# A change to a kernel

A Trainium2 kernel in raw Bass. Each change is traced through the code before it is run; then its result is given, and at the end why.

## The inputs

From the reference program:

~~~python
kernel_name = 'mk_gnn_resnorm_d1_gnn_r8_6c7342'
_drawn_inputs = setup_inputs
def setup_inputs(seed: int=0):
    np.random.seed(seed)
    _w = jnp.asarray
    def _rec_inputs():
        import jax
        import jax.numpy as jnp
        _gk = jax.random.key(seed)
        x = -0.0005121 + 1.001 * jax.random.normal(jax.random.fold_in(_gk, 1), (12500, 64), jnp.float32)
        _s = jax.random.randint(jax.random.fold_in(_gk, 2), (100000,), 0, 12500, jnp.int32)
        _d = jax.random.randint(jax.random.fold_in(_gk, 3), (100000,), 0, 12500, jnp.int32)
        _loop = jnp.arange(12500, dtype=jnp.int32)
        src = jnp.concatenate([_s, _d, _loop])
        dst = jnp.concatenate([_d, _s, _loop])
        _o = jnp.argsort(dst, stable=True)
        src = src[_o]
        dst = dst[_o]
        edge_attr_32 = 0.000216709 + 1.00012 * jax.random.normal(jax.random.fold_in(_gk, 12), (212500, 32), jnp.float32)
        return (x, src, dst, edge_attr_32)
    x, src, dst, edge_attr_32 = _rec_inputs()
    def _L0_gnn_setup():
        import jax, jax.numpy as jnp
        import numpy as np
        N_NODES = 6250
        N_EDGES = 100000
        D_NODE = 64
        D_EDGE = 32
        D_HID = 128
        def _mlp(x, W1, b1, W2, b2):
            return jax.nn.relu(x @ W1 + b1) @ W2 + b2
        key = jax.random.key(seed)
        ks = jax.random.split(key, 12)
        inp = {'nodes': jax.random.normal(ks[0], (N_NODES, D_NODE), dtype=jnp.float32), 'row': jax.random.randint(ks[1], (N_EDGES,), 0, N_NODES, dtype=jnp.int32), 'col': jax.random.randint(ks[2], (N_EDGES,), 0, N_NODES, dtype=jnp.int32), 'edge_features': jax.random.normal(ks[3], (N_EDGES, D_EDGE), dtype=jnp.float32)}
        d_in_msg = 2 * D_NODE + D_EDGE
        inp['mW1'] = jax.random.normal(ks[4], (d_in_msg, D_HID), dtype=jnp.float32) / np.sqrt(d_in_msg)
        inp['mb1'] = jnp.zeros((D_HID,), dtype=jnp.float32)
        inp['mW2'] = jax.random.normal(ks[5], (D_HID, D_NODE), dtype=jnp.float32) / np.sqrt(D_HID)
        inp['mb2'] = jnp.zeros((D_NODE,), dtype=jnp.float32)
        d_in_upd = 2 * D_NODE
        inp['uW1'] = jax.random.normal(ks[6], (d_in_upd, D_HID), dtype=jnp.float32) / np.sqrt(d_in_upd)
        inp['ub1'] = jnp.zeros((D_HID,), dtype=jnp.float32)
        inp['uW2'] = jax.random.normal(ks[7], (D_HID, D_NODE), dtype=jnp.float32) / np.sqrt(D_HID)
        inp['ub2'] = jnp.zeros((D_NODE,), dtype=jnp.float32)
        return inp
    _L0_gnn_all = _L0_gnn_setup()
    _L0_gnn_in = {k: v for k, v in _L0_gnn_all.items() if k in ('mW1', 'mb1', 'mW2', 'mb2', 'uW1', 'ub1', 'uW2', 'ub2')}
    del _L0_gnn_all
    return {'x': x, 'src': src, 'dst': dst, 'edge_attr_32': edge_attr_32, 'L0_gnn_mW1': _L0_gnn_in['mW1'], 'L0_gnn_mb1': _L0_gnn_in['mb1'], 'L0_gnn_mW2': _L0_gnn_in['mW2'], 'L0_gnn_mb2': _L0_gnn_in['mb2'], 'L0_gnn_uW1': _L0_gnn_in['uW1'], 'L0_gnn_ub1': _L0_gnn_in['ub1'], 'L0_gnn_uW2': _L0_gnn_in['uW2'], 'L0_gnn_ub2': _L0_gnn_in['ub2']}
def setup_inputs(seed=0):
    import zlib
    import numpy as np
    out = dict(_drawn_inputs(seed))
    spreads = {'L0_gnn_mb1': (0.0, 0.1),
     'L0_gnn_mb2': (0.0, 0.1),
     'L0_gnn_ub1': (0.0, 0.437),
     'L0_gnn_ub2': (0.0, 0.358)}
    factors = {}
    for name, (base, spread) in spreads.items():
        noise = np.random.default_rng([zlib.crc32(name.encode()), seed]).standard_normal(out[name].shape)
        drawn = base * np.exp(spread * noise) if base else spread * noise
        out[name] = jnp.asarray(drawn.astype(out[name].dtype))
    for name, factor in factors.items():
        out[name] = (out[name] * factor).astype(out[name].dtype)
    return out
~~~

## The kernel

This version passes the check below. Parts that the changes do not touch are left out, as marked.

~~~python
from contextlib import ExitStack
import concourse.bass as bass
from concourse import mybir
F32 = mybir.dt.float32
I32 = mybir.dt.int32
ALU = mybir.AluOpType
ACT = mybir.ActivationFunctionType
AX_X = mybir.AxisListType.X
P = 128
N, E = 12500, 212500
D, DE, H = 64, 32, 128
EPS = 1e-5
TILES = 4
GE = TILES * P
NG = -(-E // GE)
TAIL = E - (NG - 1) * GE
RING = 6
ITERS = NG // RING
REST = NG - ITERS * RING
RE = E - ITERS * RING * GE
ET = -(-E // P)
WIN = P - DE
WMAX = N - WIN
NC = 192
NP = NC // 2
CHUNKS = N // NC
LAST = (N - CHUNKS * NC) // 2
LAG = 7
XC = 4 * P
XN = N // XC
XLAST = (N - XN * XC) // 4
XR = 4
XI = XN // XR
GR = H + 1
SUM_ROWS = -(-(N + P) // P) * P
assert REST == 2 and XN == XI * XR and TAIL < P and RING % 2 == 0 and XR % 2 == 0 and 0 < LAST <= NP
assert N == 2 * (CHUNKS * NP + LAST) and N == 4 * (XN * P + XLAST) and CHUNKS > ITERS - LAG
def gnn_kernel(nc, x, xT, srcT, dst, dstT, edgeT, mW1, mb1, mW2T, mb2, uW1, ub1, uW2, ub2, out):
    table_src = nc.dram_tensor("table_src", (N, H), F32, kind="Internal").ap()
    table_dst = nc.dram_tensor("table_dst", (N, H), F32, kind="Internal").ap()
    starts_d = nc.dram_tensor("starts_d", (NG, 1), F32, kind="Internal").ap()
    sums_d = nc.dram_tensor("sums_d", (SUM_ROWS, GR), F32, kind="Internal").ap()
    with ExitStack() as ctx:
        def sb(name, shape, dt=F32):
            return ctx.enter_context(nc.sbuf_tensor(name, shape, dt))
        def pb(name, shape):
            return ctx.enter_context(nc.psum_tensor(name, shape, F32))
        def sem(name):
            return ctx.enter_context(nc.semaphore(name))
        agg = sb("agg", [P, N])
        xdeg = sb("xdeg", [P, N])
        dst_i = sb("dst_i", [P, NG * TILES], I32)
# ... lines 53 to 63 left out
        iota = sb("iota", [P, WIN])
        ones = sb("ones", [P, P])
        w_src = sb("w_src", [D, H])
        w_dst = sb("w_dst", [D + 1, H])
        mw2t = sb("mw2t", [D, H])
        mb2c = sb("mb2c", [D, D + 1])
        uw1b = sb("uw1b", [D, H])
# ... lines 71 to 73 left out
        uw2 = sb("uw2", [H, D])
        ub2b = sb("ub2b", [P, 2, D])
        eps = sb("eps", [P, 1])
        xin = sb("xin", [D + 1, XR, XC])
        upd = sb("upd", [H, NC])
        xrow = sb("xrow", [NP, 2, D])
        y = sb("y", [NP, 2, D])
        yc = sb("yc", [NP, 2, D])
        sq = sb("sq", [NP, 2, D])
        yout = sb("yout", [NP, 2, D])
# ... lines 84 to 96 left out
        rows = (gath, hid)
# ... lines 98 to 113 left out
        ps_pre = [pb(f"ps_pre{i}", [P, GE]) for i in range(2)]
        ps_sum = [pb(f"ps_sum{i}", [P, GE]) for i in range(2)]
        ps_node = pb("ps_node", [P, GE])
        ps_iota = pb("ps_iota", [P, GE])
        weights_in = sem("weights_in")
        node_w_in = sem("node_w_in")
        edge_w_in = sem("edge_w_in")
        dst_in = sem("dst_in")
        stats_in = sem("stats_in")
        x_in = [sem(f"x_in{i}") for i in range(XR)]
        xdeg_in = sem("xdeg_in")
        memsets = sem("memsets")
        consts = sem("consts")
        chain = sem("chain")
        rows_made = sem("rows_made")
        rows_out = [sem(f"rows_out{i}") for i in range(2)]
        rows_stored = [sem(f"rows_stored{i}") for i in range(XR)]
        node_w = sem("node_w")
        node_w_out = sem("node_w_out")
        starts_made = sem("starts_made")
# ... lines 134 to 140 left out
        cleared = sem("cleared")
# ... lines 142 to 160 left out
        yout_made = sem("yout_made")
        out_stored = sem("out_stored")
# ... lines 163 to 181 left out
        def after(eng, s, value):
            if not isinstance(value, int) or value > 0:
                eng.wait_ge(s, value)
        def shape(group):
            return (1, TAIL) if isinstance(group, int) and group == NG else (TILES, P)
        def after(eng, s, value):
            if not isinstance(value, int) or value > 0:
                eng.wait_ge(s, value)
        def let(eng):
            eng.sem_inc(passed, 1)
        def cols(start, count):
            return slice(start, start + count) if isinstance(start, int) else bass.ds(start, count)
        def group(it, k, back=0):
            it, k = it + (k - back) // RING, (k - back) % RING
            s = it * RING + k
            return None if isinstance(s, int) and not 0 <= s < NG else (s, it, k)
        def shape(s):
            return (1, TAIL) if isinstance(s, int) and s == NG - 1 else (TILES, P)
        def groups(eng, step, node):
            for k in range(RING):
                step(0, k)
            with eng.Fori(1, LAG) as it:
                for k in range(RING):
                    step(it, k)
            with eng.Fori(LAG, ITERS) as it:
                for k in range(RING):
                    step(it, k)
                    node(it - LAG, k, NP)
            for k in range(REST + 3):
                step(ITERS, k)
            for c in range(ITERS - LAG, CHUNKS + 1):
                for k in range(RING):
                    node(c, k, NP if c < CHUNKS else LAST)
        def all_nodes(eng, node):
            for k in range(RING):
                node(0, k, NP)
            with eng.Fori(1, CHUNKS) as c:
                for k in range(RING):
                    node(c, k, NP)
            for k in range(RING):
                node(CHUNKS, k, LAST)
        def tiles(eng, tile):
            tile(0, P)
            with eng.Fori(1, ET - 1) as t:
                tile(t, P)
            tile(ET - 1, E - (ET - 1) * P)
        def blocks(eng, part):
            part(0, P)
            with eng.Fori(1, N // P) as b:
                part(b, P)
            part(N // P, N % P)
        def chunks(eng, phase, step):
            for k in range(XR):
                step(phase, 0, k, P)
            with eng.Fori(1, XI) as it:
                for k in range(XR):
                    step(phase, it, k, P)
            step(phase, XI, 0, XLAST)
        def used(phase, it, k):
            return it + phase * (XI + (1 if k == 0 else 0))
        @block.sync
        def _(sp):
            sp.dma_start(w_src[:, :], mW1[0:D, :]).then_inc(weights_in, 16)
            sp.dma_start(w_dst[0:D, :], mW1[D:2 * D, :]).then_inc(weights_in, 16)
            sp.dma_start(w_dst[D:D + 1, :], mb1).then_inc(weights_in, 16)
            def load_x(phase, it, k, m):
                after(sp, rows_made, it * XR + (phase * (XN + 1) + k - XR + 1))
                sp.dma_start(xin[0:D, k, 0:4 * m], xT[:, cols(it * (XC * XR) + k * XC, 4 * m)]).then_inc(x_in[k], 16)
            def store_rows(phase, it, k, m):
                table = table_dst if phase else table_src
                sp.wait_ge(rows_out[phase], it * XR + (k + 1))
                to = table[cols(it * (XC * XR) + k * XC, 4 * m), :]
                sp.dma_start(to.rearrange("(p j) h -> p (j h)", j=4), rows[phase][0:m, k, :]).then_inc(rows_stored[k], 16)
            for phase in range(2):
                for k in range(XR):
                    load_x(phase, 0, k, P)
                if phase == 0:
                    whole = ITERS // 16 * 16
                    by_iter = dst[0:ITERS * RING * GE].rearrange("(p r n) -> p r n", p=ITERS, r=RING)
                    sp.dma_start(dst_s[0:whole, :, :], by_iter[0:whole, :, :]).then_inc(stats_in, 16)
                    sp.dma_start(dst_s[whole:ITERS, :, :], by_iter[whole:ITERS, :, :]).then_inc(stats_in, 16)
                    sp.dma_start(dst_x[:, :], dst[E - RE:E].rearrange("(a n) -> a n", a=1)).then_inc(stats_in, 16)
                    sp.dma_start(dst_i[:, :], dstT).then_inc(dst_in, 16)
                with sp.Fori(1, XI) as it:
                    for k in range(XR):
                        store_rows(phase, it - 1, k, P)
                        load_x(phase, it, k, P)
                store_rows(phase, XI - 1, 0, P)
                load_x(phase, XI, 0, XLAST)
                for k in range(1, XR):
                    store_rows(phase, XI - 1, k, P)
                store_rows(phase, XI, 0, XLAST)
                if phase == 0:
                    for k in range(RING):
                        sp.dma_start(rhs[WIN:P, k, :], mW1[2 * D:, :]).then_inc(edge_w_in, 16)
                    sp.dma_start(mw2t[:, :], mW2T).then_inc(node_w_in, 16)
                    sp.dma_start(mb2c[:, D:D + 1], mb2).then_inc(node_w_in, 16)
                    sp.dma_start(uw1b[:, :], uW1[D:, :]).then_inc(node_w_in, 16)
                    sp.dma_start(w_x[0:D, :], uW1[0:D, :]).then_inc(node_w_in, 16)
                    sp.dma_start(ub1c[:, :], ub1).then_inc(node_w_in, 16)
                    sp.dma_start(uw2[:, :], uW2).then_inc(node_w_in, 16)
                    for j in range(2):
                        sp.dma_start(ub2b[:, j, :], ub2.broadcast_to([P, D])).then_inc(node_w_in, 16)
            sp.dma_start(xdeg[0:D, :], xT).then_inc(xdeg_in, 16)
            sp.wait_ge(starts_ready, 1)
            sp.wait_ge(fits_ready, 1)
            fit = sp.value_load(fits[0:1, 0:1], min_val=0, max_val=1)
            for k in range(XR):
                sp.wait_ge(rows_stored[k], 16 * used(2, 0, k))
            def step(it, k):
                if not group(it, k):
                    return
                s, _, _ = group(it, k)
                t, m = shape(s)
                after(sp, gathered[k], it * (16 * TILES))
                sp.dma_start(idx[:, k, :], srcT[:, cols(s * TILES, TILES)]).then_inc(idx_in[k], 16)
                after(sp, pre_made, s - RING + 1)
                sp.dma_start(lhs[WIN:P, k, 0:t * m], edgeT[:, cols(s * GE, t * m)]).then_inc(edge_in[k], 16)
                start = sp.value_load(start_i[0:1, cols(s, 1)], min_val=0, max_val=WMAX)
                sp.dma_start(rhs[0:WIN, k, :], table_dst[bass.ds(start, WIN), :]).then_inc(win_in[k], 16)
            def node(c, k, m):
                at = cols(c * NC, 2 * m)
                if k == 0:
                    after(sp, y_made, c)
                    sp.dma_start(xrow[0:m, :, :], x[at, :].rearrange("(p j) f -> p j f", j=2)).then_inc(xrow_in, 16)
                if k == 5:
                    sp.wait_ge(yout_made, c + 1)
                    sp.dma_start(out[at, :].rearrange("(p j) f -> p j f", j=2), yout[0:m, :, :]).then_inc(out_stored, 16)
            with sp.If(fit == 1):
                groups(sp, step, node)
            with sp.Else():
                sp.wait_ge(g_zero, 1)
                sp.dma_start(sums_d.rearrange("(r p) g -> p r g", p=P),
                             g_new.rearrange("p (a g) -> p a g", a=1).broadcast_to([P, SUM_ROWS // P, GR])).then_inc(g_cleared, 16)
                def load(t, m):
                    after(sp, g_put, t * 16)
                    let(sp)
                    sp.dma_start(g_isrc[0:m, :], srcT[0:m, cols(t, 1)], allow_slow_non_contiguous=True).then_inc(g_in, 16)
                    sp.dma_start(g_idst[0:m, :], dstT[0:m, cols(t, 1)], allow_slow_non_contiguous=True).then_inc(g_in, 16)
                    sp.dma_start(g_e[:, 0:m], edgeT[:, cols(t * P, m)]).then_inc(g_in, 16)
                tiles(sp, load)
                sp.wait_ge(g_put, 16 * ET)
                def back(b, m):
                    after(sp, g_turn, b)
                    sp.dma_start(g_old[0:m, :], sums_d[cols(b * P, m), :]).then_inc(g_back, 16)
                blocks(sp, back)
                all_nodes(sp, node)
            sp.wait_ge(out_stored, 16 * (CHUNKS + 1))
        @block.gpsimd
        def _(pool):
            def then(n, ins):
                ins.then_inc(consts, 1)
                pool.wait_ge(consts, n)
            then(1, nc.gpsimd.memset(xin[D:D + 1, :, :], 1.0))
            then(2, nc.gpsimd.memset(ident[:, :], 1.0))
            then(3, nc.gpsimd.affine_select(out=ident[:, :], in_=ident[:, :], compare_op=ALU.is_equal, fill=0.0, base=0,
                                            pattern=[[-1, P]], channel_multiplier=1))
            then(4, nc.gpsimd.iota(iota[:, :], [[1, WIN]], base=0, channel_multiplier=0,
                                   allow_small_or_imprecise_dtypes=True))
            then(5, nc.gpsimd.iota(bound[:, :], [[0, 1]], base=NC * (2 - LAG), channel_multiplier=NC,
                                   allow_small_or_imprecise_dtypes=True))
            then(6, nc.gpsimd.memset(ones[:, :], 1.0))
            then(7, nc.gpsimd.memset(mb2c[:, 0:D], 0.0))
            then(8, nc.gpsimd.memset(eps[:, :], EPS))
            nc.gpsimd.memset(agg[:, :], 0.0).then_inc(cleared, 1)
            pool.wait_ge(cleared, 1)
            nc.gpsimd.memset(xdeg[D:D + 1, :], 0.0).then_inc(cleared, 1)
            pool.wait_ge(starts_made, 2)
            loop = ITERS * RING
            pool.dma_start(starts_d[0:loop, :].rearrange("(p n) a -> p (n a)", p=ITERS), low[:, :]).then_inc(starts_stored, 16)
            pool.dma_start(starts_d[loop:NG, :].rearrange("n a -> a n"), low_x[:, :]).then_inc(starts_stored, 16)
            pool.wait_ge(starts_stored, 32)
            pool.dma_start(start_b[:, :], starts_d.rearrange("n a -> a n").broadcast_to([P, NG])).then_inc(starts_in, 16)
            pool.wait_ge(fits_ready, 1)
            fit = pool.value_load(fits[0:1, 0:1], min_val=0, max_val=1)
            for k in range(XR):
                pool.wait_ge(rows_stored[k], 16 * used(1, 0, k))
            def step(it, k):
                if not group(it, k):
                    return
                s, _, _ = group(it, k)
                t, m = shape(s)
                pool.wait_ge(idx_in[k], it * 16 + 16)
                after(pool, hsum_made, s - RING + 1)
                let(pool)
                for j in range(t):
                    pool.indirect_dma_start(gath[0:m, k, j * H:(j + 1) * H], None, table_src,
                                            bass.IndirectOffsetOnAxis(ap=idx[0:m, k, j:j + 1], axis=0)).then_inc(gathered[k], 16)
            with pool.If(fit == 1):
                groups(pool, step, lambda c, k, m: None)
            with pool.Else():
                for k in range(XR):
                    pool.wait_ge(rows_stored[k], 16 * used(2, 0, k))
                nc.gpsimd.memset(g_less, 1.0).then_inc(memsets, 1)
                pool.wait_ge(memsets, 1)
                nc.gpsimd.affine_select(out=g_less, in_=g_less, compare_op=ALU.is_gt, fill=0.0, base=0,
                                        pattern=[[-1, P]], channel_multiplier=1).then_inc(g_consts, 1)
                nc.gpsimd.iota(g_spare, [[0, 1]], base=N, channel_multiplier=1,
                               allow_small_or_imprecise_dtypes=True).then_inc(g_consts, 1)
                pool.wait_ge(g_cleared, 16)
                def tile(t, m):
                    pool.wait_ge(g_in, t * 48 + 48)
                    after(pool, g_put, t * 16)
                    let(pool)
                    for got, table, ix in ((g_src, table_src, g_isrc), (g_dst, table_dst, g_idst), (g_old, sums_d, g_idst)):
                        pool.indirect_dma_start(got[0:m, :], None, table,
                                                bass.IndirectOffsetOnAxis(ap=ix[0:m, :], axis=0)).then_inc(g_got, 16)
                    pool.wait_ge(g_done, t + 1)
                    let(pool)
                    pool.indirect_dma_start(sums_d, bass.IndirectOffsetOnAxis(ap=g_iout[0:m, :], axis=0),
                                            g_new[0:m, :], None).then_inc(g_put, 16)
                tiles(pool, tile)
        @block.tensor
        def _(pe):
            pe.wait_ge(weights_in, 48)
            pe.wait_ge(consts, 8)
            def make_rows(phase, it, k, m):
                kk, w = (D + 1, w_dst) if phase else (D, w_src)
                pe.wait_ge(x_in[k], (used(phase, it, k) + 1) * 16)
                if phase == 1 and isinstance(it, int) and it == 0 and k < 2:
                    pe.wait_ge(rows_out[0], XN + 1)
                else:
                    after(pe, rows_out[phase], it * XR + (k - 1))
                for j in range(4):
                    mm = nc.tensor.matmul(ps_pre[k % 2][0:m, j * H:(j + 1) * H], xin[0:kk, k, j:4 * m:4], w[0:kk, :],
                                          start=True, stop=True)
                mm.then_inc(rows_made, 1)
            chunks(pe, 0, make_rows)
            pe.wait_ge(bad_made, 2)
            nc.tensor.matmul(ps_turn[0][0:1, 0:1], bad[:, :], ones[0:ITERS, 0:1], start=True, stop=False)
            nc.tensor.matmul(ps_turn[0][0:1, 0:1], bad_x[:, :], ones[0:1, 0:1], start=False, stop=True).then_inc(bad_summed, 1)
            chunks(pe, 1, make_rows)
            pe.wait_ge(node_w_in, 16 * 8)
            nc.tensor.matmul(ps_node[:, 0:H], mw2t[:, :], uw1b[:, :], start=True, stop=True)
            nc.tensor.matmul(ps_node[0:D + 1, H:2 * H], mb2c[:, :], uw1b[:, :], start=True, stop=True).then_inc(node_w, 1)
            pe.wait_ge(fits_ready, 1)
            pe.wait_ge(rows_out[1], XN + 1)
            pe.wait_ge(edge_w_in, 16 * RING)
            fit = pe.value_load(fits[0:1, 0:1], min_val=0, max_val=1)
            def turn(s, it, k):
                t, m = shape(s)
                pe.wait_ge(onehot_made, s + 1)
                after(pe, lhs_made, s - 1)
                for j in range(t):
                    mm = nc.tensor.transpose(ps_turn[k % 2][0:WIN, j * P:j * P + m],
                                             onehot[0:m, k, j * WIN:(j + 1) * WIN], ident[0:m, 0:m])
                mm.then_inc(turned, 1)
            def pre(s, it, k):
                t, m = shape(s)
                pe.wait_ge(lhs_made, s + 1)
                pe.wait_ge(edge_in[k], it * 16 + 16)
                pe.wait_ge(win_in[k], it * 16 + 16)
                after(pe, hsum_made, s - 1)
                for j in range(t):
                    mm = nc.tensor.matmul(ps_pre[k % 2][0:m, j * H:(j + 1) * H], lhs[:, k, j * P:j * P + m], rhs[:, k, :],
                                          start=True, stop=True)
                mm.then_inc(pre_made, 1)
            def summing(s, it, k):
                t, m = shape(s)
                pe.wait_ge(hid_made, s + 1)
                after(pe, added, 2 * (s - 1))
                for j in range(t):
                    nc.tensor.matmul(ps_sum[k % 2][:, 0:WIN], hid[0:m, k, j * H:(j + 1) * H],
                                     onehot[0:m, k, j * WIN:(j + 1) * WIN], start=(j == 0), stop=(j == t - 1))
                nc.tensor.matmul(ps_sum[k % 2][:, P:P + WIN], deg[0:WIN, k:k + 1].broadcast_to([WIN, P]), ident[0:WIN, 0:WIN],
                                 start=True, stop=True).then_inc(summed, 1)
            def step(it, k):
                for back, stage in ((0, turn), (1, pre), (2, summing)):
                    if group(it, k, back):
                        stage(*group(it, k, back))
            def node(c, k, m, general=False):
                if k == 0:
                    if general:
                        pe.wait_ge(g_copied, 2 * (N // P + 1))
                        after(pe, y_made, c)
                    else:
                        last = c * RING + (LAG - 1) * RING
                        pe.wait_ge(added, 2 * NG if isinstance(c, int) else 2 * last)
                        after(pe, y_made, c)
                    if isinstance(c, int) or not general:
                        pe.wait_ge(xdeg_in, 16)
                        pe.wait_ge(node_w_out, 2)
                    at = cols(c * NC, 2 * m)
                    nc.tensor.matmul(ps_node[:, 0:2 * m], w_agg[:, :], agg[:, at], start=True, stop=False)
                    nc.tensor.matmul(ps_node[:, 0:2 * m], w_x[:, :], xdeg[0:D + 1, at], start=False, stop=True).then_inc(upd_pre, 1)
                if k == 2:
                    pe.wait_ge(upd_made, c + 1)
                    for j in range(2):
                        mm = nc.tensor.matmul(ps_node[0:m, 2 * P + j * D:2 * P + (j + 1) * D], upd[:, j:2 * m:2], uw2[:, :],
                                              start=True, stop=True)
                    mm.then_inc(y_pre, 1)
            with pe.If(fit == 1):
                groups(pe, step, node)
            with pe.Else():
                def tile(t, m):
                    pe.wait_ge(g_in, t * 48 + 48)
                    pe.wait_ge(g_col, t + 1)
                    nc.tensor.matmul(ps_pre[0][0:m, 0:H], g_e[:, 0:m], g_w, start=True, stop=True)
                    nc.tensor.transpose(ps_turn[0][0:m, 0:m], g_col_b[0:m, 0:m], ident[0:m, 0:m]).then_inc(g_mm, 1)
                    pe.wait_ge(g_ready, t + 1)
                    nc.tensor.matmul(ps_sum[0][0:m, 0:GR], g_same[0:m, 0:m], g_h[0:m, :], start=True, stop=True).then_inc(g_comb, 1)
                tiles(pe, tile)
                def part(b, m):
                    pe.wait_ge(g_back, b * 16 + 16)
                    after(pe, g_copied, 2 * b)
                    nc.tensor.transpose(ps_turn[0][:, 0:m], g_old[0:m, 0:H], ident[0:m, 0:m])
                    nc.tensor.transpose(ps_turn[1][0:D + 1, 0:m], g_old[0:m, GR - D - 1:GR], ident[0:m, 0:m]).then_inc(g_turn, 1)
                blocks(pe, part)
                all_nodes(pe, lambda c, k, m: node(c, k, m, True))
        @block.scalar
        def _(act):
            def take_rows(phase, it, k, m):
                act.wait_ge(rows_made, it * XR + (k + 1))
                after(act, rows_stored[k], it * 16)
                nc.scalar.copy(rows[0][0:m, k, :], ps_pre[k % 2][0:m, :]).then_inc(rows_out[0], 1)
            chunks(act, 0, take_rows)
            act.wait_ge(node_w, 1)
            nc.scalar.copy(w_agg[:, :], ps_node[:, 0:H]).then_inc(node_w_out, 1)
            nc.scalar.copy(w_x[D:D + 1, :], ps_node[D:D + 1, H:2 * H]).then_inc(node_w_out, 1)
            act.wait_ge(fits_ready, 1)
            fit = act.value_load(fits[0:1, 0:1], min_val=0, max_val=1)
            def copy_turned(s, it, k):
                t, m = shape(s)
                act.wait_ge(turned, s + 1)
                after(act, summed, s - RING + 1)
                nc.scalar.activation(lhs[0:WIN, k, 0:t * m], ps_turn[k % 2][0:WIN, 0:t * m], ACT.Copy,
                                     accum_out=deg[0:WIN, k:k + 1]).then_inc(lhs_made, 1)
            def relu(s, it, k):
                t, m = shape(s)
                act.wait_ge(hsum_made, s + 1)
                h = hid[0:m, k, 0:t * H]
                nc.scalar.activation(h, h, ACT.Relu).then_inc(hid_made, 1)
            def step(it, k):
                for back, stage in ((0, copy_turned), (1, relu)):
                    if group(it, k, back):
                        stage(*group(it, k, back))
            def node(c, k, m):
                if k == 1:
                    act.wait_ge(upd_pre, c + 1)
                    after(act, y_pre, c)
                    nc.scalar.activation(upd[:, 0:2 * m], ps_node[:, 0:2 * m], ACT.Relu, bias=ub1c[:, 0:1]).then_inc(upd_made, 1)
                if k == 4:
                    act.wait_ge(var_made, c + 1)
                    nc.scalar.activation(stat[0:m, 3, :], stat[0:m, 2, :], ACT.Sqrt, bias=eps[0:m, 0:1], scale=1.0 / D).then_inc(dev_made, 1)
            with act.If(fit == 1):
                groups(act, step, node)
            with act.Else():
                def part(b, m):
                    act.wait_ge(g_turn, b + 1)
                    at = cols(b * P, m)
                    nc.scalar.copy(agg[:, at], ps_turn[0][:, 0:m]).then_inc(g_copied, 1)
                    nc.scalar.copy(xdeg[D:D + 1, at], ps_turn[1][D:D + 1, 0:m]).then_inc(g_copied, 1)
                act.wait_ge(cleared, 2)
                blocks(act, part)
                all_nodes(act, node)
        @block.vector
        def _(dve):
            steps = [0]
            def link(ins):
                steps[0] += 1
                ins.then_inc(chain, 1)
                dve.wait_ge(chain, steps[0])
            dve.wait_ge(consts, 8)
            dve.wait_ge(stats_in, 48)
            nc.vector.tensor_reduce(low[:, :], dst_s, AX_X, ALU.min)
            link(nc.vector.tensor_reduce(high[:, :], dst_s, AX_X, ALU.max))
# ... lines 548 to 569 left out
            dve.sem_inc(starts_ready, 1)
            dve.wait_ge(bad_summed, 1)
            nc.vector.tensor_scalar(fits[:, :], ps_turn[0][0:1, 0:1], 0.0, None, ALU.is_equal).then_inc(fits_ready, 1)
            def take_rows(phase, it, k, m):
                dve.wait_ge(rows_made, it * XR + (k + XN + 2))
                dve.wait_ge(rows_stored[k], used(1, it, k) * 16)
                nc.vector.tensor_copy(rows[1][0:m, k, :], ps_pre[k % 2][0:m, :]).then_inc(rows_out[1], 1)
            chunks(dve, 1, take_rows)
            dve.wait_ge(fits_ready, 1)
            fit = dve.value_load(fits[0:1, 0:1], min_val=0, max_val=1)
            def onehots(s, it, k):
                t, m = shape(s)
                after(dve, summed, s - RING + 1)
                to = onehot[0:m, k, 0:t * WIN].rearrange("p (t w) -> p t w", t=t)
                at = dst_rel[0:m, cols(s * TILES, t)].rearrange("p (t a) -> p t a", a=1)
                nums = ps_iota[0:m, 0:WIN].rearrange("p (a w) -> p a w", a=1)
                nc.vector.tensor_tensor(to, nums.broadcast_to([m, t, WIN]), at.broadcast_to([m, t, WIN]),
                                        ALU.is_equal).then_inc(onehot_made, 1)
            def add_gathered(s, it, k):
                t, m = shape(s)
                dve.wait_ge(pre_made, s + 1)
                dve.wait_ge(gathered[k], it * (16 * TILES) + 16 * t)
                after(dve, summed, s - RING + 1)
                nc.vector.tensor_tensor(hid[0:m, k, 0:t * H], ps_pre[k % 2][0:m, 0:t * H], gath[0:m, k, 0:t * H],
                                        ALU.add).then_inc(hsum_made, 1)
            def add_sums(s, it, k):
                dve.wait_ge(summed, s + 1)
                after(dve, added, 2 * s)
                start = dve.value_load(start_i[0:1, cols(s, 1)], min_val=0, max_val=WMAX)
                at = bass.ds(start, WIN)
                nc.vector.tensor_tensor(agg[:, at], agg[:, at], ps_sum[k % 2][:, 0:WIN], ALU.add).then_inc(added, 1)
                nc.vector.tensor_tensor(xdeg[D:D + 1, at], xdeg[D:D + 1, at], ps_sum[k % 2][D:D + 1, P:P + WIN],
                                        ALU.add).then_inc(added, 1)
            def step(it, k):
                for back, stage in ((0, onehots), (1, add_gathered), (3, add_sums)):
                    if group(it, k, back):
                        stage(*group(it, k, back))
            def node(c, k, m):
                whole = [m, 2, D]
                if k == 3:
                    dve.wait_ge(y_pre, c + 1)
                    dve.wait_ge(xrow_in, c * 16 + 16)
                    after(dve, yout_made, c)
                    nc.vector.tensor_tensor(y[0:m, :, :], ps_node[0:m, 2 * P:2 * P + 2 * D].rearrange("p (j f) -> p j f", j=2),
                                            xrow[0:m, :, :], ALU.add).then_inc(y_step, 1)
                    dve.wait_ge(y_step, c * 5 + 1)
                    nc.vector.tensor_tensor(y[0:m, :, :], y[0:m, :, :], ub2b[0:m, :, :], ALU.add).then_inc(y_step, 1)
                    dve.wait_ge(y_step, c * 5 + 2)
                    nc.vector.tensor_reduce(stat[0:m, 0, :], y[0:m, :, :], AX_X, ALU.add).then_inc(y_step, 1)
                    dve.wait_ge(y_step, c * 5 + 3)
                    nc.vector.tensor_scalar(stat[0:m, 1, :], stat[0:m, 0, :], 1.0 / D, None, ALU.mult).then_inc(y_step, 1)
                    dve.wait_ge(y_step, c * 5 + 4)
                    mean = stat[0:m, 1, :].rearrange("p (j a) -> p j a", a=1)
                    nc.vector.tensor_tensor(yc[0:m, :, :], y[0:m, :, :], mean.broadcast_to(whole), ALU.subtract).then_inc(y_step, 1)
                    dve.wait_ge(y_step, c * 5 + 5)
                    nc.vector.tensor_tensor(sq[0:m, :, :], yc[0:m, :, :], yc[0:m, :, :], ALU.mult).then_inc(y_made, 1)
                    dve.wait_ge(y_made, c + 1)
                    nc.vector.tensor_reduce(stat[0:m, 2, :], sq[0:m, :, :], AX_X, ALU.add).then_inc(var_made, 1)
                if k == 5:
                    dve.wait_ge(dev_made, c + 1)
                    after(dve, out_stored, c * 16)
                    nc.vector.reciprocal(stat[0:m, 0, :], stat[0:m, 3, :]).then_inc(inv_made, 1)
                    dve.wait_ge(inv_made, c + 1)
                    inv = stat[0:m, 0, :].rearrange("p (j a) -> p j a", a=1)
                    nc.vector.tensor_tensor(yout[0:m, :, :], yc[0:m, :, :], inv.broadcast_to(whole), ALU.mult).then_inc(yout_made, 1)
            dve.wait_ge(cleared, 2)
            dve.wait_ge(node_w_in, 16 * 8)
            with dve.If(fit == 1):
                groups(dve, step, node)
            with dve.Else():
                for k in range(XR):
                    dve.wait_ge(rows_stored[k], 16 * used(2, 0, k))
                nc.vector.memset(g_new, 0.0).then_inc(g_zero, 1)
                link(nc.vector.memset(g_h[:, H:GR], 1.0))
                dve.wait_ge(g_consts, 2)
                dve.wait_ge(g_cleared, 16)
                def tile(t, m):
                    def then(ins, n):
                        ins.then_inc(g_step, 1)
                        dve.wait_ge(g_step, t * 10 + n)
# ... lines 650 to 668 left out
def kernel(**inputs):
# ... lines 670 to 674 left out
    def by_tile(a):
        return _np.pad(a, (0, NG * GE - E)).reshape(NG * TILES, P).T
# ... lines 677 to 685 left out
    for name, a in zip(names, laid):
        a = _np.ascontiguousarray(a)
        arrays[f"in_{name}_dram"] = a
        args.append(nc.dram_tensor(f"in_{name}_dram", a.shape, _mybir.dt.from_np(a.dtype), kind="ExternalInput").ap())
    args.append(nc.dram_tensor("out_0_dram", (N, D), F32, kind="ExternalOutput").ap())
# ... lines 691 to 694 left out
~~~

## The check

Each version is built for the chip and then run in the instruction-level simulator with its race detector on. The run must end, and the outputs must be finite and agree with the reference within bounds. A version can fail by a data race, a semaphore race, a deadlock, NaN or inf, wrong values, a read of memory that it has not written, or a refusal by the build. The simulator fills memory that was never written with NaN and refuses most reads of bytes that still belong to an earlier tile. The race detector takes semaphore waits and drains, with what follows from them, as order. Queue order serves between TensorE's matmuls and transposes, except in the row-tile case below; on another engine it does not order a compute instruction's write after an earlier compute instruction's read, whatever the distance. It also counts as data races, when nothing orders them, two engines on one PSUM bank and 32-partition quadrant, reads included; two matmuls from different row tiles of one tiling mode into one bank and quadrant; and two Pool instructions in which different Q7 cores both read or both write the same 16 partitions, the cores being counted from each operand's start partition. A wait on an engine's compute instruction covers its earlier compute instructions. Most reads of SBUF or PSUM bytes last written under another tensor's name are refused, padding included.

## Change 1, to the kernel above

~~~diff
--- before.py
+++ after.py
@@ -29,11 +29,11 @@
 XC = 4 * P
 XN = N // XC
 XLAST = (N - XN * XC) // 4
-XR = 4
-XI = XN // XR
+XL = 4
+TABLE = [(q, P if q < XN else XLAST) for q in range(XN + 1)]
 GR = H + 1
 SUM_ROWS = -(-(N + P) // P) * P
-assert REST == 2 and XN == XI * XR and TAIL < P and RING % 2 == 0 and XR % 2 == 0 and 0 < LAST <= NP
+assert REST == 2 and TAIL < P and RING % 2 == 0 and 0 < LAST <= NP
 assert N == 2 * (CHUNKS * NP + LAST) and N == 4 * (XN * P + XLAST) and CHUNKS > ITERS - LAG
 def gnn_kernel(nc, x, xT, srcT, dst, dstT, edgeT, mW1, mb1, mW2T, mb2, uW1, ub1, uW2, ub2, out):
     table_src = nc.dram_tensor("table_src", (N, H), F32, kind="Internal").ap()
@@ -64,7 +64,8 @@
         iota = sb("iota", [P, WIN])
         ones = sb("ones", [P, P])
         w_src = sb("w_src", [D, H])
-        w_dst = sb("w_dst", [D + 1, H])
+        w_dst = sb("w_dst", [D, H])
+        mb1b = sb("mb1b", [P, 4, H])
         mw2t = sb("mw2t", [D, H])
         mb2c = sb("mb2c", [D, D + 1])
         uw1b = sb("uw1b", [D, H])
@@ -74,7 +75,6 @@
         uw2 = sb("uw2", [H, D])
         ub2b = sb("ub2b", [P, 2, D])
         eps = sb("eps", [P, 1])
-        xin = sb("xin", [D + 1, XR, XC])
         upd = sb("upd", [H, NC])
         xrow = sb("xrow", [NP, 2, D])
         y = sb("y", [NP, 2, D])
@@ -116,18 +116,18 @@
         ps_node = pb("ps_node", [P, GE])
         ps_iota = pb("ps_iota", [P, GE])
         weights_in = sem("weights_in")
+        mb1_in = sem("mb1_in")
         node_w_in = sem("node_w_in")
         edge_w_in = sem("edge_w_in")
         dst_in = sem("dst_in")
         stats_in = sem("stats_in")
-        x_in = [sem(f"x_in{i}") for i in range(XR)]
-        xdeg_in = sem("xdeg_in")
+        x_in = [sem(f"x_in{i}") for i in range(-(-(XN + 1) // XL))]
         memsets = sem("memsets")
         consts = sem("consts")
         chain = sem("chain")
         rows_made = sem("rows_made")
         rows_out = [sem(f"rows_out{i}") for i in range(2)]
-        rows_stored = [sem(f"rows_stored{i}") for i in range(XR)]
+        rows_stored = [sem(f"rows_stored{i}") for i in range(RING)]
         node_w = sem("node_w")
         node_w_out = sem("node_w_out")
         starts_made = sem("starts_made")
@@ -230,47 +230,29 @@
             with eng.Fori(1, N // P) as b:
                 part(b, P)
             part(N // P, N % P)
-        def chunks(eng, phase, step):
-            for k in range(XR):
-                step(phase, 0, k, P)
-            with eng.Fori(1, XI) as it:
-                for k in range(XR):
-                    step(phase, it, k, P)
-            step(phase, XI, 0, XLAST)
-        def used(phase, it, k):
-            return it + phase * (XI + (1 if k == 0 else 0))
+        def stored(eng, phase, k):
+            eng.wait_ge(rows_stored[k], 16 * sum(q % RING == k for p in range(phase + 1) for q, _ in TABLE))
         @block.sync
         def _(sp):
             sp.dma_start(w_src[:, :], mW1[0:D, :]).then_inc(weights_in, 16)
             sp.dma_start(w_dst[0:D, :], mW1[D:2 * D, :]).then_inc(weights_in, 16)
-            sp.dma_start(w_dst[D:D + 1, :], mb1).then_inc(weights_in, 16)
-            def load_x(phase, it, k, m):
-                after(sp, rows_made, it * XR + (phase * (XN + 1) + k - XR + 1))
-                sp.dma_start(xin[0:D, k, 0:4 * m], xT[:, cols(it * (XC * XR) + k * XC, 4 * m)]).then_inc(x_in[k], 16)
-            def store_rows(phase, it, k, m):
-                table = table_dst if phase else table_src
-                sp.wait_ge(rows_out[phase], it * XR + (k + 1))
-                to = table[cols(it * (XC * XR) + k * XC, 4 * m), :]
-                sp.dma_start(to.rearrange("(p j) h -> p (j h)", j=4), rows[phase][0:m, k, :]).then_inc(rows_stored[k], 16)
-            for phase in range(2):
-                for k in range(XR):
-                    load_x(phase, 0, k, P)
-                if phase == 0:
+            for i in range(len(x_in)):
+                at = slice(i * XL * XC, min((i + 1) * XL * XC, N))
+                sp.dma_start(xdeg[0:D, at], xT[:, at]).then_inc(x_in[i], 16)
+                if i == 0:
                     whole = ITERS // 16 * 16
                     by_iter = dst[0:ITERS * RING * GE].rearrange("(p r n) -> p r n", p=ITERS, r=RING)
                     sp.dma_start(dst_s[0:whole, :, :], by_iter[0:whole, :, :]).then_inc(stats_in, 16)
                     sp.dma_start(dst_s[whole:ITERS, :, :], by_iter[whole:ITERS, :, :]).then_inc(stats_in, 16)
                     sp.dma_start(dst_x[:, :], dst[E - RE:E].rearrange("(a n) -> a n", a=1)).then_inc(stats_in, 16)
-                    sp.dma_start(dst_i[:, :], dstT).then_inc(dst_in, 16)
-                with sp.Fori(1, XI) as it:
-                    for k in range(XR):
-                        store_rows(phase, it - 1, k, P)
-                        load_x(phase, it, k, P)
-                store_rows(phase, XI - 1, 0, P)
-                load_x(phase, XI, 0, XLAST)
-                for k in range(1, XR):
-                    store_rows(phase, XI - 1, k, P)
-                store_rows(phase, XI, 0, XLAST)
+            sp.dma_start(dst_i[:, :], dstT).then_inc(dst_in, 16)
+            for j in range(4):
+                sp.dma_start(mb1b[:, j, :], mb1.broadcast_to([P, H])).then_inc(mb1_in, 16)
+            for phase, table in enumerate((table_src, table_dst)):
+                for q, m in TABLE:
+                    sp.wait_ge(rows_out[phase], q + 1)
+                    to = table[q * XC:q * XC + 4 * m, :]
+                    sp.dma_start(to.rearrange("(p j) h -> p (j h)", j=4), rows[phase][0:m, q % RING, :]).then_inc(rows_stored[q % RING], 16)
                 if phase == 0:
                     for k in range(RING):
                         sp.dma_start(rhs[WIN:P, k, :], mW1[2 * D:, :]).then_inc(edge_w_in, 16)
@@ -282,12 +264,11 @@
                     sp.dma_start(uw2[:, :], uW2).then_inc(node_w_in, 16)
                     for j in range(2):
                         sp.dma_start(ub2b[:, j, :], ub2.broadcast_to([P, D])).then_inc(node_w_in, 16)
-            sp.dma_start(xdeg[0:D, :], xT).then_inc(xdeg_in, 16)
             sp.wait_ge(starts_ready, 1)
             sp.wait_ge(fits_ready, 1)
             fit = sp.value_load(fits[0:1, 0:1], min_val=0, max_val=1)
-            for k in range(XR):
-                sp.wait_ge(rows_stored[k], 16 * used(2, 0, k))
+            for k in range(RING):
+                stored(sp, 1, k)
             def step(it, k):
                 if not group(it, k):
                     return
@@ -301,12 +282,9 @@
                 sp.dma_start(rhs[0:WIN, k, :], table_dst[bass.ds(start, WIN), :]).then_inc(win_in[k], 16)
             def node(c, k, m):
                 at = cols(c * NC, 2 * m)
-                if k == 0:
+                if k == 5:
                     after(sp, y_made, c)
                     sp.dma_start(xrow[0:m, :, :], x[at, :].rearrange("(p j) f -> p j f", j=2)).then_inc(xrow_in, 16)
-                if k == 5:
-                    sp.wait_ge(yout_made, c + 1)
-                    sp.dma_start(out[at, :].rearrange("(p j) f -> p j f", j=2), yout[0:m, :, :]).then_inc(out_stored, 16)
             with sp.If(fit == 1):
                 groups(sp, step, node)
             with sp.Else():
@@ -332,7 +310,7 @@
             def then(n, ins):
                 ins.then_inc(consts, 1)
                 pool.wait_ge(consts, n)
-            then(1, nc.gpsimd.memset(xin[D:D + 1, :, :], 1.0))
+            then(1, nc.gpsimd.memset(ones[:, :], 1.0))
             then(2, nc.gpsimd.memset(ident[:, :], 1.0))
             then(3, nc.gpsimd.affine_select(out=ident[:, :], in_=ident[:, :], compare_op=ALU.is_equal, fill=0.0, base=0,
                                             pattern=[[-1, P]], channel_multiplier=1))
@@ -340,12 +318,12 @@
                                    allow_small_or_imprecise_dtypes=True))
             then(5, nc.gpsimd.iota(bound[:, :], [[0, 1]], base=NC * (2 - LAG), channel_multiplier=NC,
                                    allow_small_or_imprecise_dtypes=True))
-            then(6, nc.gpsimd.memset(ones[:, :], 1.0))
-            then(7, nc.gpsimd.memset(mb2c[:, 0:D], 0.0))
-            then(8, nc.gpsimd.memset(eps[:, :], EPS))
+            then(6, nc.gpsimd.memset(mb2c[:, 0:D], 0.0))
+            then(7, nc.gpsimd.memset(eps[:, :], EPS))
             nc.gpsimd.memset(agg[:, :], 0.0).then_inc(cleared, 1)
             pool.wait_ge(cleared, 1)
             nc.gpsimd.memset(xdeg[D:D + 1, :], 0.0).then_inc(cleared, 1)
+            pool.wait_ge(cleared, 2)
             pool.wait_ge(starts_made, 2)
             loop = ITERS * RING
             pool.dma_start(starts_d[0:loop, :].rearrange("(p n) a -> p (n a)", p=ITERS), low[:, :]).then_inc(starts_stored, 16)
@@ -354,8 +332,8 @@
             pool.dma_start(start_b[:, :], starts_d.rearrange("n a -> a n").broadcast_to([P, NG])).then_inc(starts_in, 16)
             pool.wait_ge(fits_ready, 1)
             fit = pool.value_load(fits[0:1, 0:1], min_val=0, max_val=1)
-            for k in range(XR):
-                pool.wait_ge(rows_stored[k], 16 * used(1, 0, k))
+            for k in range(RING):
+                stored(pool, 0, k)
             def step(it, k):
                 if not group(it, k):
                     return
@@ -370,8 +348,8 @@
             with pool.If(fit == 1):
                 groups(pool, step, lambda c, k, m: None)
             with pool.Else():
-                for k in range(XR):
-                    pool.wait_ge(rows_stored[k], 16 * used(2, 0, k))
+                for k in range(RING):
+                    stored(pool, 1, k)
                 nc.gpsimd.memset(g_less, 1.0).then_inc(memsets, 1)
                 pool.wait_ge(memsets, 1)
                 nc.gpsimd.affine_select(out=g_less, in_=g_less, compare_op=ALU.is_gt, fill=0.0, base=0,
@@ -393,29 +371,29 @@
                 tiles(pool, tile)
         @block.tensor
         def _(pe):
-            pe.wait_ge(weights_in, 48)
-            pe.wait_ge(consts, 8)
-            def make_rows(phase, it, k, m):
-                kk, w = (D + 1, w_dst) if phase else (D, w_src)
-                pe.wait_ge(x_in[k], (used(phase, it, k) + 1) * 16)
-                if phase == 1 and isinstance(it, int) and it == 0 and k < 2:
-                    pe.wait_ge(rows_out[0], XN + 1)
-                else:
-                    after(pe, rows_out[phase], it * XR + (k - 1))
-                for j in range(4):
-                    mm = nc.tensor.matmul(ps_pre[k % 2][0:m, j * H:(j + 1) * H], xin[0:kk, k, j:4 * m:4], w[0:kk, :],
-                                          start=True, stop=True)
-                mm.then_inc(rows_made, 1)
-            chunks(pe, 0, make_rows)
+            pe.wait_ge(weights_in, 32)
+            def make_rows(phase):
+                for q, m in TABLE:
+                    pe.wait_ge(x_in[q // XL], 16)
+                    if phase and q < 2:
+                        pe.wait_ge(rows_out[0], len(TABLE) - 1 + q)
+                    else:
+                        after(pe, rows_out[phase], q - 1)
+                    for j in range(4):
+                        mm = nc.tensor.matmul(ps_pre[q % 2][0:m, j * H:(j + 1) * H], xdeg[0:D, q * XC + j:q * XC + 4 * m:4],
+                                              (w_src, w_dst)[phase][:, :], start=True, stop=True)
+                    mm.then_inc(rows_made, 1)
+            make_rows(0)
             pe.wait_ge(bad_made, 2)
+            pe.wait_ge(consts, 7)
             nc.tensor.matmul(ps_turn[0][0:1, 0:1], bad[:, :], ones[0:ITERS, 0:1], start=True, stop=False)
             nc.tensor.matmul(ps_turn[0][0:1, 0:1], bad_x[:, :], ones[0:1, 0:1], start=False, stop=True).then_inc(bad_summed, 1)
-            chunks(pe, 1, make_rows)
+            make_rows(1)
             pe.wait_ge(node_w_in, 16 * 8)
             nc.tensor.matmul(ps_node[:, 0:H], mw2t[:, :], uw1b[:, :], start=True, stop=True)
             nc.tensor.matmul(ps_node[0:D + 1, H:2 * H], mb2c[:, :], uw1b[:, :], start=True, stop=True).then_inc(node_w, 1)
             pe.wait_ge(fits_ready, 1)
-            pe.wait_ge(rows_out[1], XN + 1)
+            pe.wait_ge(rows_out[1], len(TABLE))
             pe.wait_ge(edge_w_in, 16 * RING)
             fit = pe.value_load(fits[0:1, 0:1], min_val=0, max_val=1)
             def turn(s, it, k):
@@ -459,12 +437,11 @@
                         pe.wait_ge(added, 2 * NG if isinstance(c, int) else 2 * last)
                         after(pe, y_made, c)
                     if isinstance(c, int) or not general:
-                        pe.wait_ge(xdeg_in, 16)
                         pe.wait_ge(node_w_out, 2)
                     at = cols(c * NC, 2 * m)
                     nc.tensor.matmul(ps_node[:, 0:2 * m], w_agg[:, :], agg[:, at], start=True, stop=False)
                     nc.tensor.matmul(ps_node[:, 0:2 * m], w_x[:, :], xdeg[0:D + 1, at], start=False, stop=True).then_inc(upd_pre, 1)
-                if k == 2:
+                if k == 1:
                     pe.wait_ge(upd_made, c + 1)
                     for j in range(2):
                         mm = nc.tensor.matmul(ps_node[0:m, 2 * P + j * D:2 * P + (j + 1) * D], upd[:, j:2 * m:2], uw2[:, :],
@@ -490,11 +467,10 @@
                 all_nodes(pe, lambda c, k, m: node(c, k, m, True))
         @block.scalar
         def _(act):
-            def take_rows(phase, it, k, m):
-                act.wait_ge(rows_made, it * XR + (k + 1))
-                after(act, rows_stored[k], it * 16)
-                nc.scalar.copy(rows[0][0:m, k, :], ps_pre[k % 2][0:m, :]).then_inc(rows_out[0], 1)
-            chunks(act, 0, take_rows)
+            for q, m in TABLE:
+                act.wait_ge(rows_made, q + 1)
+                after(act, rows_stored[q % RING], q // RING * 16)
+                nc.scalar.copy(rows[0][0:m, q % RING, :], ps_pre[q % 2][0:m, :]).then_inc(rows_out[0], 1)
             act.wait_ge(node_w, 1)
             nc.scalar.copy(w_agg[:, :], ps_node[:, 0:H]).then_inc(node_w_out, 1)
             nc.scalar.copy(w_x[D:D + 1, :], ps_node[D:D + 1, H:2 * H]).then_inc(node_w_out, 1)
@@ -516,13 +492,17 @@
                     if group(it, k, back):
                         stage(*group(it, k, back))
             def node(c, k, m):
-                if k == 1:
+                if k == 0:
                     act.wait_ge(upd_pre, c + 1)
                     after(act, y_pre, c)
                     nc.scalar.activation(upd[:, 0:2 * m], ps_node[:, 0:2 * m], ACT.Relu, bias=ub1c[:, 0:1]).then_inc(upd_made, 1)
-                if k == 4:
+                if k == 3:
                     act.wait_ge(var_made, c + 1)
                     nc.scalar.activation(stat[0:m, 3, :], stat[0:m, 2, :], ACT.Sqrt, bias=eps[0:m, 0:1], scale=1.0 / D).then_inc(dev_made, 1)
+                if k == 5:
+                    act.wait_ge(yout_made, c + 1)
+                    act.dma_start(out[cols(c * NC, 2 * m), :].rearrange("(p j) f -> p j f", j=2),
+                                  yout[0:m, :, :]).then_inc(out_stored, 16)
             with act.If(fit == 1):
                 groups(act, step, node)
             with act.Else():
@@ -541,7 +521,7 @@
                 steps[0] += 1
                 ins.then_inc(chain, 1)
                 dve.wait_ge(chain, steps[0])
-            dve.wait_ge(consts, 8)
+            dve.wait_ge(consts, 7)
             dve.wait_ge(stats_in, 48)
             nc.vector.tensor_reduce(low[:, :], dst_s, AX_X, ALU.min)
             link(nc.vector.tensor_reduce(high[:, :], dst_s, AX_X, ALU.max))
@@ -570,11 +550,14 @@
             dve.sem_inc(starts_ready, 1)
             dve.wait_ge(bad_summed, 1)
             nc.vector.tensor_scalar(fits[:, :], ps_turn[0][0:1, 0:1], 0.0, None, ALU.is_equal).then_inc(fits_ready, 1)
-            def take_rows(phase, it, k, m):
-                dve.wait_ge(rows_made, it * XR + (k + XN + 2))
-                dve.wait_ge(rows_stored[k], used(1, it, k) * 16)
-                nc.vector.tensor_copy(rows[1][0:m, k, :], ps_pre[k % 2][0:m, :]).then_inc(rows_out[1], 1)
-            chunks(dve, 1, take_rows)
+            dve.wait_ge(mb1_in, 64)
+            for q, m in TABLE:
+                dve.wait_ge(rows_made, len(TABLE) + q + 1)
+                if q >= RING:
+                    dve.wait_ge(rows_stored[q % RING], 16 * (sum(r % RING == q % RING for r, _ in TABLE) + q // RING))
+                nc.vector.tensor_tensor(rows[1][0:m, q % RING, :].rearrange("p (j h) -> p j h", j=4),
+                                        ps_pre[q % 2][0:m, :].rearrange("p (j h) -> p j h", j=4), mb1b[0:m, :, :],
+                                        ALU.add).then_inc(rows_out[1], 1)
             dve.wait_ge(fits_ready, 1)
             fit = dve.value_load(fits[0:1, 0:1], min_val=0, max_val=1)
             def onehots(s, it, k):
@@ -606,7 +589,7 @@
                         stage(*group(it, k, back))
             def node(c, k, m):
                 whole = [m, 2, D]
-                if k == 3:
+                if k == 2:
                     dve.wait_ge(y_pre, c + 1)
                     dve.wait_ge(xrow_in, c * 16 + 16)
                     after(dve, yout_made, c)
@@ -625,7 +608,7 @@
                     nc.vector.tensor_tensor(sq[0:m, :, :], yc[0:m, :, :], yc[0:m, :, :], ALU.mult).then_inc(y_made, 1)
                     dve.wait_ge(y_made, c + 1)
                     nc.vector.tensor_reduce(stat[0:m, 2, :], sq[0:m, :, :], AX_X, ALU.add).then_inc(var_made, 1)
-                if k == 5:
+                if k == 4:
                     dve.wait_ge(dev_made, c + 1)
                     after(dve, out_stored, c * 16)
                     nc.vector.reciprocal(stat[0:m, 0, :], stat[0:m, 3, :]).then_inc(inv_made, 1)
@@ -637,8 +620,8 @@
             with dve.If(fit == 1):
                 groups(dve, step, node)
             with dve.Else():
-                for k in range(XR):
-                    dve.wait_ge(rows_stored[k], 16 * used(2, 0, k))
+                for k in range(RING):
+                    stored(dve, 1, k)
                 nc.vector.memset(g_new, 0.0).then_inc(g_zero, 1)
                 link(nc.vector.memset(g_h[:, H:GR], 1.0))
                 dve.wait_ge(g_consts, 2)
~~~

### Trace

1. The diff, hunk by hunk.
   - Constants: `XR`/`XI` go, `XL = 4` and `TABLE` come. `XN = 12500 // 512 = 24` and `XLAST = 53`, so `TABLE` has 25 entries, q = 0..24.
   - Buffers: `w_dst` shrinks to [64, 128], `mb1b` [128, 4, 128] is new, `xin` goes.
   - Semaphores: `mb1_in` is new, `x_in` becomes ceil(25/4) = 7, `xdeg_in` goes, `rows_stored` becomes 6.
   - Helpers: `chunks` and `used` go, `stored` comes.
   - SP: loads xT straight into `xdeg[0:D]`, loads `mb1b`, stores rows from slot `q % RING`. `xrow` moves to k == 5 and the output store leaves.
   - Pool: constants renumbered 1..7, a wait on `cleared`, and `stored` waits.
   - PE: table matmuls are unrolled and read `xdeg`, with new `rows_out[0]` waits at the phase turn. `consts` becomes 7, and the second node matmul moves to k == 1.
   - ACT: an unrolled copy loop, node stages at k 0 and 3, output DMA at k 5.
   - DVE: adds `mb1b` while evacuating, skips the `rows_stored` wait for q < 6, node stages at k 2 and 4.

2. Space and shapes. `xin` held 4·512·4 = 8192 bytes per partition and `mb1b` holds 2048, so SBUF use falls. `gath` and `hid` are already indexed by k up to RING - 1 in `step`, so slot 5 exists. The last matmul reads `xdeg[0:D, 12288+j:12500:4]`, which is 53 columns for each j in 0..3. Stationary 64×53 and moving 64×128 give output [53, 128], inside one 2 KiB bank.

3. Are the table inputs written before they are read? `x_in[i]` covers columns i·2048 to (i+1)·2048, and q waits `x_in[q // XL]`. For q = 3 the columns are 1536..2047, index 0. For q = 24 the index is 6 and the slice is 12288..12500. Each semaphore has one DMA and is waited at 16. Later node matmuls follow all seven waits on PE, which covers the removed `xdeg_in`. Row 64 is the Pool memset's, and `cleared` 2 is waited by DVE, or by ACT in the other branch.

4. Are the constants complete? `eps` is now number 7, and DVE and PE wait 7. ACT reads `eps` after `var_made`, which DVE makes after that wait. PE's first use of `ones` follows `pe.wait_ge(consts, 7)`. The phase 0 matmuls use no Pool constant.

5. The PSUM turn inside phase 0. Entry q writes `ps_pre[q % 2]` after `rows_out[0] >= q - 1`. For q = 2 that is 1, so ACT has copied entry 0 out of bank 0. For q = 24 it is 23, so entries 0..22 are copied, and entry 22 was the last in bank 0. The order holds.

6. The turn between phases. The line is `pe.wait_ge(rows_out[0], len(TABLE) - 1 + q)`, with 25 entries.
   - q = 0 waits 24, so ACT's copies of entries 0..23 are complete.
   - The next matmuls write `ps_pre[0]`. Which entry used bank 0 last? Entry 24, since 24 % 2 = 0. Entry 23 used bank 1.
   - ACT's copy of entry 24, `nc.scalar.copy(rows[0][0:m, q % RING, :], ps_pre[q % 2][0:m, :])`, reads partitions 0..52 of `ps_pre[0]` and raises `rows_out[0]` to 25.
   - The replaced code waited `XN + 1`, also 25, for both of its first two entries. The new formula would fit an even number of entries, and 25 is odd.

7. Does another wait between the phases cover that copy? PE waits `bad_made` 2, `consts` 7 and `x_in[0]`. `consts` is Pool's and `x_in[0]` is a load. The producer of `bad_made` is in left-out lines. The printed data path of `bad` is dst statistics, `low`/`high` and the starts, which needs nothing from ACT's copy loop. ACT's only increments before `node_w` are `rows_out[0]`, and on the printed lines just PE and SP wait on them. SP's stores after `rows_out[0] >= 25` raise `rows_stored` and then load weights, and PE waits for neither before phase 1, q = 0. So a matmul writes `ps_pre[0]`, partitions 0..127, with no order after ACT's read of the same bank and quadrants 0 and 1. The Trainium skill's page "PSUM — Partial Sum Buffer" says the hardware does not arbitrate a TensorE write against a ScalarE access there; it raises a collision. This is a race.

8. Phase 1, q = 1 waits 25 and is sound. For q = 2 the wait is `rows_out[1] >= 1`. DVE copies entry q after `rows_made >= 25 + q + 1`, matching PE's counts. DVE reads one PSUM tensor and `mb1b` in SBUF, both fp32, after `mb1_in` 64, the full total of four loads.

9. The `rows_stored` sharing. DVE skips its wait for q < 6, so SP can issue phase 1's store of entry 0 while phase 0's store of entry 24 is in flight, both raising `rows_stored[0]`. Pool waits `stored(pool, 0, 0)` = 16·5 = 80. Could phase 1 increments fill that count? The page "DMA: Bandwidth & Descriptors" warns that two DMAs in flight on one semaphore can let a partial wait pass early. The old DVE wait for `used(1, it, k) * 16` applied on the first trip too and kept them apart. So this is a second fault, of the semaphore kind. The gathers themselves stay ordered, because `idx_in` comes from SP after `stored(sp, 1, k)`. For q = 6 DVE waits 16·(5 + 1) = 96, every store issued so far on slot 0, which is sound.

10. Does the moved `xrow` load block? In trip `it`, DVE at k = 2 needs the load that SP issues after `step(it, 5)`. That step needs `pre_made` 6·it, made by PE in `step(it, 0)`, and gathers of trip it - 1. Neither needs DVE past k = 2. No cycle appears.

11. The other node stages. PE k = 0, ACT k = 0, PE k = 1, DVE k = 2, ACT k = 3, DVE k = 4, ACT k = 5 run in dependency order. DVE's `step(it, 2)` needs PE's `step(it, 2)`, which follows PE's k = 1 node. That node needs only ACT's k = 0. ACT's DMA waits `yout_made` c + 1, and DVE waits `out_stored` c·16 before it overwrites `yout`. SP's final wait counts all the stores.

12. Ranking. The earlier fault is the phase turn: the matmul into `ps_pre[0]` with ACT's read of entry 24 unordered, since the wait is 24 where the copy completes at 25. It exists on every schedule as a missing order. The `rows_stored[0]` fault needs a phase 1 store, which comes after that matmul. The forecast is a data race on the PSUM bank, with the semaphore race as the alternative report.

Verdict before the run: it fails with a data race (chance of passing: 3 in 100).

### Result

The version failed with a data race.

~~~text
PsumBankConflict: PSUM bank conflict (core 0): Activation READ(ps_pre0) and the earlier PE WRITE(ps_pre0) both use PSUM bank 2, partitions 0-31, and nothing orders them: the earlier instruction is PE instruction #106 and engine Activation is only synchronized with PE instructions through #100.
Prior Instruction I-1433 :  PE Matmult out=[dt.float32@ps_pre0_set+384:[[512, 128], [1, 128]]] in=[dt.float32@w_dst_set:[[128, 64], [1, 128]], dt.float32@xdeg_set+3:[[12500, 64], [4, 128]]] start_tensor_calc=True stop_tensor_calc=True tile_size=(64, 128) tile_position=(0, 0)  update:S[rows_made]++1
Current Instruction I-2334 : ACT TensorCopy wait:S[rows_stored0]>=64 out=[dt.float32@gath_set:[[3072, 53], [1, 512]]] in=[dt.float32@ps_pre0_set:[[512, 53], [1, 512]]]  update:S[rows_out0]++1
~~~

## Trying a fix

Steps 6 and 7 found it. PE #106 is the fourth `w_dst` matmul of phase 1, q = 0; Activation's 53-partition read is entry 24, ordered only through PE #100. Entries 0 and 1 must wait for 25 copies. Step 9's skipped `rows_stored` wait needs restoring too.

~~~diff
--- before.py
+++ after.py
@@ -377,5 +377,5 @@
                     pe.wait_ge(x_in[q // XL], 16)
                     if phase and q < 2:
-                        pe.wait_ge(rows_out[0], len(TABLE) - 1 + q)
+                        pe.wait_ge(rows_out[0], len(TABLE))
                     else:
                         after(pe, rows_out[phase], q - 1)
@@ -554,6 +554,5 @@
             for q, m in TABLE:
                 dve.wait_ge(rows_made, len(TABLE) + q + 1)
-                if q >= RING:
-                    dve.wait_ge(rows_stored[q % RING], 16 * (sum(r % RING == q % RING for r, _ in TABLE) + q // RING))
+                dve.wait_ge(rows_stored[q % RING], 16 * (sum(r % RING == q % RING for r, _ in TABLE) + q // RING))
                 nc.vector.tensor_tensor(rows[1][0:m, q % RING, :].rearrange("p (j h) -> p j h", j=4),
                                         ps_pre[q % 2][0:m, :].rearrange("p (j h) -> p j h", j=4), mb1b[0:m, :, :],
~~~

PE now waits for all 25 copies before it reuses either bank. DVE waits 80 on slot 0 and 64 on slots 1 to 5, so every phase 1 store follows the phase 0 stores that Pool counts. Those stores need only ACT's copies, so no cycle arises. The remaining risk is a hidden fault in the moved node stages or a left-out line, and both look small. Chance of passing: 87 in 100.

The patched version passed the check.

The pass confirms the patches together: the phase turn's missing order is cured. It does not test the restored DVE wait alone, and the patched version was not run on a chip. That wait gives up the skip for entries 0 to 5, so DVE's first phase 1 writes into `rows[1]` wait for phase 0's stores in the same slots. "Entries 0 and 1 must wait for 25 copies" is too strong: entry 1 needs 24, since entry 23 last used `ps_pre[1]`.

## Why change 1 failed

The deciding rule is that one engine's read and another's write on one PSUM bank and quadrant need an order; it stands in the check and in the PSUM page. Before the change, the wait for `XN + 1` copies gave that order at the phase turn. A chip could be harmed: that page reports `PSUM_COLLISION` and wrong data in colliding reads, and a late copy would take phase 1 rows into `table_src` (not run).

The trace in hindsight. Step 6 decided it and step 7 found no other order; both hold. Step 7 rested partly on the left-out producer of `bad_made`, and the message settles that doubt, since it says that nothing orders the two instructions. Step 9's second fault was reported by no run. An increment that a wait does not count but that could fill its count must be ordered after the wait or after the increments that it counted, and the skipped DVE wait left Pool's count of 80 with neither. The patched version restores that wait, so whether the checker would have named the fault is not known. Its pass agrees with step 10 that the moved `xrow` load closes no cycle.

To carry over. When a PSUM ring restarts at index 0 after a pass, work out which entry last used each bank, and see that the next write there is ordered after that entry's copy, by the reader's count or by another chain of waits. With two banks, a wait that adds q to the length minus one fits only an even number of entries.
